# Expert token pipeline: order of the first token loads, and early placement of expert 2's transposed-token split on ScalarE and VectorE

A Trainium2 kernel in raw Bass, reviewed for correctness before it was run.

## The reference

~~~python
import numpy as np
import jax
import jax.numpy as jnp
def _softmax(x, axis=-1):
    return jax.nn.softmax(x, axis=axis)
def _gelu(x):
    return jax.nn.gelu(x, approximate=True)
def _silu(x):
    return jax.nn.silu(x)
def _sigmoid(x):
    return jax.nn.sigmoid(x)
def _layernorm(x, axis=-1, eps=1e-05):
    m = jnp.mean(x, axis=axis, keepdims=True)
    v = jnp.var(x, axis=axis, keepdims=True)
    return (x - m) / jnp.sqrt(v + eps)
def _scatter_add(tgt, idx, src, axis=0):
    return tgt.at[idx].add(src)
def _segment_sum(src, seg, n):
    return jax.ops.segment_sum(src, seg, n)
kernel_name = 'mk_gnn_ffn_d2_gnn_r8_f6a076'
def setup_inputs(seed: int=0):
    np.random.seed(seed)
    _w = jnp.asarray
    def _rec_inputs():
        import jax
        import jax.numpy as jnp
        _gk = jax.random.key(seed)
        x = -0.0002117 + 1 * jax.random.normal(jax.random.fold_in(_gk, 1), (1250, 512), jnp.float32)
        src = jax.random.randint(jax.random.fold_in(_gk, 2), (40000,), 0, 1250, jnp.int32)
        dst = jnp.minimum((1250 * jax.random.uniform(jax.random.fold_in(_gk, 3), (40000,)) ** 2.0).astype(jnp.int32), 9999)
        _o = jnp.argsort(dst, stable=True)
        src = src[_o]
        dst = dst[_o]
        return (x, src, dst)
    x, src, dst = _rec_inputs()
    def _L0_gnn_setup():
        import jax, jax.numpy as jnp
        import numpy as np
        N, E, H, D_IN, D_PRIME = (6250, 100000, 8, 512, 64)
        def _segment_softmax(scores, seg, num_segments):
            smax = jax.ops.segment_max(scores, seg, num_segments=num_segments)
            ex = jnp.exp(scores - smax[seg])
            denom = jax.ops.segment_sum(ex, seg, num_segments=num_segments)
            return ex / denom[seg]
        key = jax.random.key(seed)
        ks = jax.random.split(key, 6)
        x = jax.random.normal(ks[0], (N, D_IN), dtype=jnp.float32)
        edge_index = jax.random.randint(ks[1], (2, E), 0, N)
        Ws = jax.random.normal(ks[2], (H, D_IN, D_PRIME), dtype=jnp.float32) * 0.05
        Wb = jax.random.normal(ks[3], (H, D_PRIME), dtype=jnp.float32) * 0.05
        a_w = jax.random.normal(ks[4], (H, 2 * D_PRIME), dtype=jnp.float32) * 0.05
        a_b = jax.random.normal(ks[5], (H,), dtype=jnp.float32) * 0.05
        return dict(x=x, edge_index=edge_index, Ws=Ws, Wb=Wb, a_w=a_w, a_b=a_b)
    _L0_gnn_all = _L0_gnn_setup()
    _L0_gnn_in = {k: v for k, v in _L0_gnn_all.items() if k in ('Ws', 'Wb', 'a_w', 'a_b')}
    del _L0_gnn_all
    def _L0_ffn_setup():
        import jax, jax.numpy as jnp
        import numpy as np
        B, S, D, E, O = (1024, 256, 512, 16, 512)
        key = jax.random.key(seed)
        k_x, k_wg, k_bg, k_we, k_be = jax.random.split(key, 5)
        scale_g = 1.0 / np.sqrt(D)
        scale_e = 1.0 / np.sqrt(D)
        return {'x': jax.random.normal(k_x, (B, S, D), dtype=jnp.float32), 'Wg': jax.random.uniform(k_wg, (D, E), jnp.float32, -scale_g, scale_g), 'bg': jax.random.uniform(k_bg, (E,), jnp.float32, -scale_g, scale_g), 'We': jax.random.uniform(k_we, (E, D, O), jnp.float32, -scale_e, scale_e), 'be': jax.random.uniform(k_be, (E, O), jnp.float32, -scale_e, scale_e)}
    _L0_ffn_all = _L0_ffn_setup()
    _L0_ffn_in = {k: v for k, v in _L0_ffn_all.items() if k in ('Wg', 'bg', 'We', 'be')}
    del _L0_ffn_all
    def _L1_gnn_setup():
        import jax, jax.numpy as jnp
        import numpy as np
        N_NODES = 6250
        N_EDGES = 50000
        IN_DIM = 512
        OUT_DIM = 512
        key = jax.random.key(seed)
        k1, k2, k3, k4 = jax.random.split(key, 4)
        x = jax.random.normal(k1, (N_NODES, IN_DIM), dtype=jnp.float32)
        edge_index = jax.random.randint(k2, (2, N_EDGES), 0, N_NODES, dtype=jnp.int64)
        W = jax.random.normal(k3, (OUT_DIM, IN_DIM), dtype=jnp.float32) / np.sqrt(IN_DIM)
        b = jax.random.normal(k4, (OUT_DIM,), dtype=jnp.float32) * 0.01
        return {'x': x, 'edge_index': edge_index, 'W': W, 'b': b}
    _L1_gnn_all = _L1_gnn_setup()
    _L1_gnn_in = {k: v for k, v in _L1_gnn_all.items() if k in ('W', 'b')}
    del _L1_gnn_all
    def _L1_ffn_setup():
        import jax, jax.numpy as jnp
        import numpy as np
        B, S, H, E, F = (4, 256, 512, 8, 512)
        key = jax.random.key(seed)
        k = jax.random.split(key, 7)
        x = jax.random.normal(k[0], (B, S, H), dtype=jnp.float32)
        Wr = jax.random.normal(k[1], (H, E), dtype=jnp.float32) / np.sqrt(H)
        br = jnp.zeros((E,), dtype=jnp.float32)
        W1 = jax.random.normal(k[2], (E, H, F), dtype=jnp.float32) / np.sqrt(H)
        b1 = jnp.zeros((E, F), dtype=jnp.float32)
        W2 = jax.random.normal(k[3], (E, F, H), dtype=jnp.float32) / np.sqrt(F)
        b2 = jnp.zeros((E, H), dtype=jnp.float32)
        return {'x': x, 'Wr': Wr, 'br': br, 'W1': W1, 'b1': b1, 'W2': W2, 'b2': b2}
    _L1_ffn_all = _L1_ffn_setup()
    _L1_ffn_in = {k: v for k, v in _L1_ffn_all.items() if k in ('Wr', 'br', 'W1', 'b1', 'W2', 'b2')}
    del _L1_ffn_all
    return {'x': x, 'src': src, 'dst': dst, 'L0_gnn_Ws': _L0_gnn_in['Ws'], 'L0_gnn_Wb': _L0_gnn_in['Wb'], 'L0_gnn_a_w': _L0_gnn_in['a_w'], 'L0_gnn_a_b': _L0_gnn_in['a_b'], 'L0_ffn_Wg': _L0_ffn_in['Wg'], 'L0_ffn_bg': _L0_ffn_in['bg'], 'L0_ffn_We': _L0_ffn_in['We'], 'L0_ffn_be': _L0_ffn_in['be'], 'L1_gnn_W': _L1_gnn_in['W'], 'L1_gnn_b': _L1_gnn_in['b'], 'L1_ffn_Wr': _L1_ffn_in['Wr'], 'L1_ffn_br': _L1_ffn_in['br'], 'L1_ffn_W1': _L1_ffn_in['W1'], 'L1_ffn_b1': _L1_ffn_in['b1'], 'L1_ffn_W2': _L1_ffn_in['W2'], 'L1_ffn_b2': _L1_ffn_in['b2']}
def reference(x, src, dst, L0_gnn_Ws, L0_gnn_Wb, L0_gnn_a_w, L0_gnn_a_b, L0_ffn_Wg, L0_ffn_bg, L0_ffn_We, L0_ffn_be, L1_gnn_W, L1_gnn_b, L1_ffn_Wr, L1_ffn_br, L1_ffn_W1, L1_ffn_b1, L1_ffn_W2, L1_ffn_b2):
    import jax
    import jax.numpy as jnp
    def _L0_gnn_ref(x, edge_index, Ws, Wb, a_w, a_b):
        import jax, jax.numpy as jnp
        import numpy as np
        N, E, H, D_IN, D_PRIME = (6250, 100000, 8, 512, 64)
        def _segment_softmax(scores, seg, num_segments):
            smax = jax.ops.segment_max(scores, seg, num_segments=num_segments)
            ex = jnp.exp(scores - smax[seg])
            denom = jax.ops.segment_sum(ex, seg, num_segments=num_segments)
            return ex / denom[seg]
        v_src, v_tgt = (edge_index[0], edge_index[1])
        n = x.shape[0]
        outs = []
        for h in range(Ws.shape[0]):
            Wx = x @ Ws[h] + Wb[h]
            d = Wx.shape[-1]
            s = Wx[v_tgt] @ a_w[h, :d] + Wx[v_src] @ a_w[h, d:] + a_b[h]
            s = jax.nn.leaky_relu(s, negative_slope=0.2)
            alpha = _segment_softmax(s, v_tgt, n)
            outs.append(jax.ops.segment_sum(alpha[:, None] * Wx[v_src], v_tgt, num_segments=n))
        return jnp.stack(outs, axis=1).reshape(n, -1)
    def _L0_ffn_ref(x, Wg, bg, We, be):
        import jax, jax.numpy as jnp
        import numpy as np
        B, S, D, E, O = (1024, 256, 512, 16, 512)
        scores = jax.nn.softmax(jnp.mean(x, axis=1) @ Wg + bg, axis=-1)
        idx = jnp.argmax(scores, axis=-1)
        gate = jnp.take_along_axis(scores, idx[:, None], axis=-1)
        W_sel = We[idx]
        b_sel = be[idx]
        y = jnp.einsum('bsd,bdo->bso', x, W_sel) + b_sel[:, None, :]
        return gate[:, :, None] * y
    def _L1_gnn_ref(x, edge_index, W, b):
        import jax, jax.numpy as jnp
        import numpy as np
        N_NODES = 6250
        N_EDGES = 50000
        IN_DIM = 512
        OUT_DIM = 512
        n = x.shape[0]
        loops = jnp.arange(n, dtype=edge_index.dtype)
        row = jnp.concatenate([edge_index[0], loops])
        col = jnp.concatenate([edge_index[1], loops])
        deg = jax.ops.segment_sum(jnp.ones(row.shape[0], dtype=x.dtype), row, num_segments=n)
        dis = jax.lax.rsqrt(deg)
        norm = dis[row] * dis[col]
        h = x @ W.T + b
        out = jax.ops.segment_sum(norm[:, None] * h[row], col, num_segments=n)
        return jax.nn.relu(out)
    def _L1_ffn_ref(x, Wr, br, W1, b1, W2, b2):
        import jax, jax.numpy as jnp
        import numpy as np
        B, S, H, E, F = (4, 256, 512, 8, 512)
        b, s, h = x.shape
        xt = x.reshape(-1, h)
        logits = xt @ Wr + br
        probs = jax.nn.softmax(logits, axis=-1)
        G = jnp.max(probs, axis=-1)
        idx = jnp.argmax(probs, axis=-1)
        h1 = jax.nn.relu(jnp.einsum('nh,ehf->nef', xt, W1) + b1)
        eo = jnp.einsum('nef,efh->neh', h1, W2) + b2
        Eout = jnp.take_along_axis(eo, idx[:, None, None], axis=1)[:, 0, :]
        y = G[:, None] * Eout
        return y.reshape(b, s, h)
    edge_index = jnp.stack([src, dst])
    x = x + _L0_gnn_ref(_layernorm(x, axis=-1), edge_index, L0_gnn_Ws, L0_gnn_Wb, L0_gnn_a_w, L0_gnn_a_b)
    x = x + _L0_ffn_ref(_layernorm(x, axis=-1)[None], L0_ffn_Wg, L0_ffn_bg, L0_ffn_We, L0_ffn_be)[0]
    x = x + _L1_gnn_ref(_layernorm(x, axis=-1), edge_index, L1_gnn_W, L1_gnn_b)
    x = x + _L1_ffn_ref(_layernorm(x, axis=-1)[None], L1_ffn_Wr, L1_ffn_br, L1_ffn_W1, L1_ffn_b1, L1_ffn_W2, L1_ffn_b2)[0]
    return x
_drawn_inputs = setup_inputs
def setup_inputs(seed=0):
    import zlib
    import numpy as np
    out = dict(_drawn_inputs(seed))
    spreads = {'L1_ffn_br': (0.0, 0.1), 'L1_ffn_b1': (0.0, 0.311), 'L1_ffn_b2': (0.0, 0.1)}
    factors = {'L0_gnn_a_b': 4.349, 'L0_ffn_be': 6.353, 'L1_gnn_b': 2.976}
    for name, (base, spread) in spreads.items():
        noise = np.random.default_rng([zlib.crc32(name.encode()), seed]).standard_normal(out[name].shape)
        drawn = base * np.exp(spread * noise) if base else spread * noise
        out[name] = jnp.asarray(drawn.astype(out[name].dtype))
    for name, factor in factors.items():
        out[name] = (out[name] * factor).astype(out[name].dtype)
    return out
~~~

## The kernel before

This version passed the check below.

Parts that the change does not touch are left out, as marked.

~~~python
import math
import numpy as np
import concourse.bass as bass
from concourse import mybir
from contextlib import ExitStack
F32 = mybir.dt.float32
F16 = mybir.dt.float16
I32 = mybir.dt.int32
ALU = mybir.AluOpType
ACT = mybir.ActivationFunctionType
AX = mybir.AxisListType
P = 128
NODES, D = 1250, 512
T = (NODES + P - 1) // P
NP = T * P
LAST = NODES - (T - 1) * P
K = D // P
EDGES = 40000
CH = 3
GE = CH * P
NG = (EDGES + GE - 1) // GE
GLAST = EDGES - (NG - 1) * GE
WN = 16
NW = NP // WN
RW = WN * T
NPAIR = NG + NW - 1
LB = 8
LC = LB * CH
NB = NPAIR // LB
MAXPASS = (NG * NW + NPAIR - 1) // NPAIR
H, F = 8, 64
FE = F + 1
E0, E1 = 16, 8
S1 = 208
SPILL = E1 * S1
NO = (NODES - S1 + P - 1) // P
ROW = D + 3 + E1
FAR = 4096
WS = 256.0
RZ = 4
WARM = 8
FILL = 6
FILL_A = 24
BY_ACT = (0, 1, 2, 3, 4, 6, 7, 8, 9)
AT_VALUE, AT_WEIGH, AT_NUMER, AT_LOW = 2, 4, 6, 7
STEEP = 1e30
RX = 4
RW32 = 6
BEGIN = {1 + t: t for t in range(T)}
LIN_SLOTS = ((0,), (1, 2), (), (3, 4), (5, 6), (7,), (8, 9), (10, 11))
B_GW = max(BEGIN) + 2
B_CS = B_GW + K
B_EXP = B_CS + 3
AHEAD = 3
EPS = 1e-5
SLOPE = 0.2
def gnn_ffn_kernel(nc, x_d, src_d, dst_d, Ws_d, Wb_d, aw_d, ab_d, Wg_d, bg_d, We_d, be_d, gW_d, gb_d,
                   Wr_d, br_d, W1_d, b1_d, W2_d, b2_d, out_d):
    ctx = ExitStack()
    with ctx:
        def sb(name, shape, dt=F32):
            return ctx.enter_context(nc.sbuf_tensor(name, shape, dt))
        sems = {}
        def sem(name):
            if name not in sems:
                sems[name] = ctx.enter_context(nc.semaphore(name))
# ... lines 67 to 155 left out
        x2T, _ = carve(aux, 0, [T, 2, K, P], F16)
        xs, o = carve(aux, 0, [RX, 2, ROW])
        ids, o = carve(aux, o, [RX, 2], I32)
        token16, _ = carve(aux, 0, [T, 2, D], F16)
        Wb_bc, o = carve(aux, 2 * NP, [H, F])
# ... lines 161 to 186 left out
        NZ, NC = len(zmask), len(weighted)
# ... lines 188 to 234 left out
        b1o, at = carve(small, at, [K])
        gsum, at = carve(small, at, [RX, 2])
        gate, at = carve(small, at, [RX, 2])
        gate_ws, at = carve(small, at, [RX, 2])
        iotaM = sb("iotaM", [P, NO])
        iotaJ = sb("iotaJ", [P, NO])
# ... lines 241 to 243 left out
        bank = [ctx.enter_context(nc.psum_tensor(f"bank{i}", [P, 512], F32)) for i in range(8)]
        thr_d = nc.dram_tensor("thr_scratch", [H, NP], F32, kind="Internal").ap()
        xp_d = nc.dram_tensor("xperm_scratch", [SPILL + NO * P, ROW], F32, kind="Internal").ap()
# ... lines 247 to 249 left out
        def at_least(eng, name, value):
            if isinstance(value, int) and value <= 0:
                return
            eng.wait_ge(sem(name), value)
# ... lines 254 to 270 left out
        def acc_region(h, t):
            return bank[4 * (h % 2) + t // 3][:, (t % 3) * 2 * FE:(t % 3 + 1) * 2 * FE]
        @block.sync
        def _(sp):
            sp.wait_ge(sem("pads"), 2)
            full = (NG - 1) * GE
            for i_d, i_sb in ((src_d, src_i), (dst_d, dst_i)):
                sp.dma_start(i_sb[0:NG - 1, :], i_d[0:full].rearrange("(g e) -> g e", e=GE)).then_inc(sem("ld_edges"), 16)
                sp.dma_start(i_sb[NG - 1:NG, 0:GLAST], i_d[full:EDGES].rearrange("(g e) -> g e", g=1)).then_inc(sem("ld_edges"), 16)
            for k in range(K):
                sp.dma_start(W0[:, k, :, :], Ws_d[:, k * P:(k + 1) * P, :].rearrange("h p f -> p h f")).then_inc(sem("ld_w0"), 16)
            sp.dma_start(Wb_bc, Wb_d.partition_broadcast(P)).then_inc(sem("ld_x"), 16)
            sp.dma_start(ab_bc, ab_d.partition_broadcast(P)).then_inc(sem("ld_x"), 16)
            sp.wait_ge(sem("pads"), 3)
            sp.dma_start(x[:, 0:T - 1, :], x_d[0:(T - 1) * P, :].rearrange("(t p) d -> p t d", p=P)).then_inc(sem("ld_x"), 16)
            sp.dma_start(x[0:LAST, T - 1, :], x_d[(T - 1) * P:NODES, :]).then_inc(sem("ld_x"), 16)
            sp.dma_start(gW, gW_d.rearrange("(k p) i -> p k i", p=P)).then_inc(sem("ld_gw"), 16)
            for dst, src in ((gb_bc[:, :], gb_d.partition_broadcast(P)),
                             (Wg[:, :, :], Wg_d.rearrange("(k p) e -> p k e", p=P)),
                             (Wr[:, :, :], Wr_d.rearrange("(k p) e -> p k e", p=P)),
                             (bg[:, :], bg_d.rearrange("(a e) -> a e", a=1)),
                             (br_bc[:, :], br_d.partition_broadcast(P)),
                             (b1_nat[:, :], b1_d.rearrange("e (k p) -> (e k) p", p=P))):
                sp.dma_start(dst, src).then_inc(sem("ld_w1"), 16)
            sp.wait_ge(sem("zero_set"), 1)
            sp.dma_start(xp_d.rearrange("(j p) d -> p j d", p=P),
                         zero[:, 0:1, :].to_broadcast([P, SPILL // P + NO, ROW])).then_inc(sem("xp_zeroed"), 16)
            sp.wait_ge(sem("thrT_ready"), 3)
            sp.dma_start(thr_d, thrT[0:H, :]).then_inc(sem("thr_out"), 16)
            sp.wait_ge(sem("thr_out"), 16)
            for h in range(H):
                if h >= 2:
                    sp.wait_ge(sem("cz_made"), T * (h - 1))
                sp.dma_start(thr_bc[:, h % 2, :], thr_d[h, :].partition_broadcast(P)).then_inc(sem(f"thr_ld{h % 2}"), 16)
            sp.wait_ge(sem("gate_idx"), 1)
            e = sp.value_load(gidx[0:1, 0:1], min_val=0, max_val=E0 - 1)
            for k in range(K):
                sp.dma_start(We32[:, k, :], We_d[bass.ds(e, 1), k * P:(k + 1) * P, :].rearrange("a p o -> (a p) o")).then_inc(sem(f"ld_we{k}"), 16)
            sp.dma_start(be_bc[:, :], be_d[bass.ds(e, 1), :].rearrange("a o -> (a o)").partition_broadcast(P)).then_inc(sem("ld_be"), 16)
            def load_weights(e):
                r = e % RW32
                for l, w_d in enumerate((W1_d, W2_d)):
                    sp.dma_start(W32[r][:, l, :, :], w_d[e].rearrange("(k p) f -> p k f", p=P)).then_inc(sem(f"ld_w32_{r}"), 16)
            for k in range(K):
                sp.wait_ge(sem(f"ld_we{k}"), 16)
            for e in range(3):
                load_weights(e)
            sp.wait_ge(sem("b2_zeroed"), 1)
            for q in (0, 32):
                sp.dma_start(b2_nat[q:q + E1, :], b2_d).then_inc(sem("ld_b2"), 16)
            sp.wait_ge(sem("scattered"), 16 * T)
            sp.wait_ge(sem("xs_psum"), 2)
            def load_tokens(e):
                sp.dma_start(xs[:, e % RX, :, :], xp_d[e * S1:e * S1 + 2 * P, :].rearrange("(j p) d -> p j d", p=P)).then_inc(sem(f"ld_xs{e % RX}"), 16)
            for e in range(RX):
                load_tokens(e)
            sp.wait_ge(sem("agg_done"), T)
            for e in range(3, RW32):
                load_weights(e)
            for e in range(2, E1):
                if e + RW32 - 3 < E1 and e >= 3:
                    sp.wait_ge(sem("w_lo0"), e - 2)
                    sp.wait_ge(sem("w_lo1"), e - 2)
                    load_weights(e + RW32 - 3)
                if e + 2 in range(RX, E1):
                    sp.wait_ge(sem(f"put{(e + 2) % RX}"), 32 * ((e + 2) // RX))
                    load_tokens(e + 2)
            for r in range(RX):
                sp.wait_ge(sem(f"put{r}"), 32 * (E1 // RX))
            n = sp.value_load(nspill[0:1, 0:1], min_val=0, max_val=NO)
            sp.sem_inc(sem("o_done"), 1)
            with sp.If(n > 0):
                sp.wait_ge(sem("o_scattered"), 16 * T)
                with sp.Fori(0, n) as i:
                    sp.wait_ge(sem("o_done"), i + 1)
                    sp.sem_inc(sem("sp_step"), 1)
                    e = sp.value_load(te[0:1, bass.ds(i, 1)], min_val=0, max_val=E1 - 1)
                    sp.dma_start(W32[0][:, 0, :, :], W1_d[bass.ds(e, 1), :, :].rearrange("a (k p) f -> p (a k) f", p=P)).then_inc(sem("o_ld"), 16)
                    sp.dma_start(W32[0][:, 1, :, :], W2_d[bass.ds(e, 1), :, :].rearrange("a (k p) f -> p (a k) f", p=P)).then_inc(sem("o_ld"), 16)
                    sp.dma_start(gb_bc[:, :], b2_d[bass.ds(e, 1), :].rearrange("a o -> (a o)").partition_broadcast(P)).then_inc(sem("o_ld"), 16)
                    sp.dma_start(xs[:, 0, 0, :], xp_d[bass.ds(i * P + SPILL, P), :]).then_inc(sem("o_ld"), 16)
                sp.wait_ge(sem("o_done"), n + 1)
                sp.sem_inc(sem("sp_step"), 1)
        @block.gpsimd
        def _(g):
            nc.gpsimd.memset(src_i[96:NG, :], 0).then_inc(sem("pads"), 1)
            nc.gpsimd.memset(dst_i[96:NG, :], NP).then_inc(sem("pads"), 1)
            nc.gpsimd.memset(x[96:P, T - 1, :], 0.0).then_inc(sem("pads"), 1)
            g.wait_ge(sem("pads"), 3)
            nc.gpsimd.memset(a_blk, 0.0).then_inc(sem("a_zeroed"), 1)
            nc.gpsimd.memset(ones[:, :], 1.0).then_inc(sem("pc"), 1)
            nc.gpsimd.memset(ident[:, :], 0.0).then_inc(sem("pc"), 1)
            g.wait_ge(sem("pc"), 2)
            nc.gpsimd.affine_select(out=tri[:, :], in_=ones[:, :], compare_op=ALU.is_gt, fill=0.0,
                                    base=0, pattern=[[1, P]], channel_multiplier=-1)
            nc.gpsimd.affine_select(out=ident[:, :], in_=ident[:, :], compare_op=ALU.not_equal, fill=1.0,
                                    base=0, pattern=[[-1, P]], channel_multiplier=1).then_inc(sem("pc"), 1)
            kw = dict(allow_small_or_imprecise_dtypes=True, channel_multiplier=0)
            nc.gpsimd.iota(iotaK, [[1, NPAIR]], base=0, **kw)
            nc.gpsimd.iota(iota_lo, [[1, P]], base=0, **kw)
            nc.gpsimd.memset(ones16, 1.0)
            nc.gpsimd.iota(iota_q, [[1, RW]], base=1, **kw).then_inc(sem("consts"), 1)
            nc.gpsimd.memset(zero[:, 0, :], 0.0).then_inc(sem("zero_set"), 1)
            nc.gpsimd.iota(iota8[:, :], [[1, E1]], base=-99, **kw)
            nc.gpsimd.iota(iota16[:, :], [[1, E0]], base=-99, **kw)
            nc.gpsimd.iota(iotaM[:, :], [[P, NO]], base=S1, **kw)
            nc.gpsimd.iota(iotaJ[:, :], [[1, NO]], base=0, **kw)
            nc.gpsimd.affine_select(out=valid[:, :], in_=ones[:, 0:1], compare_op=ALU.is_gt, fill=0.0,
                                    base=LAST, pattern=[[0, 1]], channel_multiplier=-1)
# ... lines 380 to 399 left out
            def put(e):
                g.wait_ge(sem("res_made"), 2 * (e + 1))
                r = e % RX
                for j, m in enumerate((P, S1 - P)):
                    nc.gpsimd.indirect_dma_start(out_d, bass.IndirectOffsetOnAxis(ap=ids[0:m, r, j:j + 1], axis=0),
# ... lines 405 to 438 left out
        def _(a):
# ... lines 440 to 506 left out
            for b in range(NB):
                if b in BEGIN:
                    ln_sqrt(BEGIN[b])
                def middle(k):
                    if k == 1 and b - 1 in BEGIN:
                        t = BEGIN[b - 1]
                        ln_norm(t, x[:, t, :], xh_ring[:, t % 2, :])
                    if k == LB - 3 and b + 1 < NB:
                        at.append(targets(mybir.EngineType.Activation, (b + 1) * LB))
                    if b == B_EXP and k % 2 == 0:
                        exponential(k // 2)
                    if b == B_EXP + 1 and k == 1:
                        act(sd[0:1, 0:1], zero16[0:1, 0:1], ACT.Sigmoid)
                    if k == 3 and b - 1 in BEGIN:
                        t = BEGIN[b - 1]
                        if t >= 2:
# ... lines 523 to 563 left out
            for h in range(H):
                a.wait_ge(sem(f"thr_ld{h % 2}"), 16 * (h // 2 + 1))
                for m in range(len(BY_ACT)):
                    mask(h, m)
                    if m == 4 and h + 1 < H:
                        hi(h + 1)
            def degree(s):
# ... lines 571 to 627 left out
                    a.wait_ge(sem("token_lo"), t - 1)
                for dst in (xh_ring[:, t % 2, :], token16[:, t, 0, :]):
                    ins = act(dst, x[:, t, :], ACT.Identity, bias=row[:, t, D:D + 1], scale=row[:, t, D + 1:D + 2])
                ins.then_inc(sem("token_hi"), 1)
            relu(0)
            ln_sqrt(3 * T)
            relu(1)
            for t in range(T - 1):
                rows_copy(t)
                if t + 2 < T:
                    ln_sqrt(3 * T + t + 1)
                    token_rows(t)
                    relu(t + 2)
            token_rows(T - 2)
            rows_copy(T - 1)
            ln_sqrt(4 * T - 1)
            token_rows(T - 1)
            def rows(e):
                r = e % RX
                a.wait_ge(sem(f"ld_xs{r}"), 16 * (e // RX + 1))
                a.wait_ge(sem("xs_psum"), 2 * e)
                for j in range(2):
                    act(xh_ring[:, j, :], xs[:, r, j, 0:D], ACT.Identity, bias=xs[:, r, j, D:D + 1],
                        scale=xs[:, r, j, D + 1:D + 2]).then_inc(sem("xs_normed"), 1)
            def gates(e):
                r = e % RX
                for j in range(2):
                    lg_x = xs[:, r, j, D + 3:ROW]
                    act(lg_x, lg_x, ACT.Exp, accum_out=gsum[:, r, j:j + 1]).then_inc(sem("gates_summed"), 1)
            def x_hi(e):
                if e >= 2:
                    a.wait_ge(sem("m1_done"), 2 * (e - 1))
                for q in range(2):
                    a.wait_ge(sem("xs_psum"), 2 * e + q + 1)
                    act(xT16[:, e % 2, 0, 2 * q:2 * q + 2, :], token_bank(e, q)[:, 0:2 * S1].rearrange("p (k m) -> p k m", k=2),
                        ACT.Copy).then_inc(sem("x_hi"), 1)
            def hidden(e):
                for q in range(2):
                    i = 2 * e + q
                    a.wait_ge(sem("m1_done"), i + 1)
                    if i >= 2:
                        a.wait_ge(sem("h_lo16"), i - 1)
                    for b in range(2):
                        f = 2 * q + b
                        act(h32[:, q, b, :], bank[2 + q][:, b * S1:(b + 1) * S1], ACT.Relu,
                            bias=b1T[:, e, f:f + 1], scale=1.0 / WS).then_inc(sem("h32_made"), 1)
            x_hi(0)
            w_hi(1, 0)
            hidden(0)
            w_hi(1, 1)
            rows(1)
            x_hi(1)
            rows(2)
            w_hi(2, 0)
            for e in range(3):
                gates(e)
            for e in range(E1):
                if e + 1 < E1:
                    hidden(e + 1)
                if e + 2 < E1:
                    x_hi(e + 2)
                if e + 3 < E1:
                    w_hi(e + 3, 0)
                    rows(e + 3)
                    gates(e + 3)
                if e + 2 < E1:
                    w_hi(e + 2, 1)
            n = a.value_load(nspill[0:1, 0:1], min_val=0, max_val=NO)
            with a.If(n > 0):
                with a.Fori(0, n) as i:
                    a.wait_ge(sem("o_ld"), 64 * i + 64)
                    a.sem_inc(sem("act_step"), 1)
                    act(xs[:, 0, 0, D + 3:ROW], xs[:, 0, 0, D + 3:ROW], ACT.Exp, accum_out=gsum[:, 0, 0:1]).then_inc(sem("o_summed"), 1)
                    a.wait_ge(sem("o_xT_psum"), i + 1)
                    a.sem_inc(sem("act_step"), 1)
                    act(xT_ring[:, 0, :, :], bank[0][:, :].rearrange("p (k m) -> p k m", k=K), ACT.Copy).then_inc(sem("o_xT"), 1)
                    a.wait_ge(sem("o_m1"), i + 1)
                    a.sem_inc(sem("act_step"), 1)
                    for f in range(K):
                        act(xT_ring[:, 1, f, :], bank[2][:, f * P:(f + 1) * P], ACT.Relu, bias=b1o[:, f:f + 1]).then_inc(sem("o_hT"), 1)
        @block.vector
        def _(v):
            V = nc.vector
            count = [0]
            def link(ins):
                count[0] += 1
                ins.then_inc(sem("dve"), 1)
                v.wait_ge(sem("dve"), count[0])
            def ln_stats(n, xt, keep=None):
                i = n % 2
                m = mv[:, i, :] if keep is None else keep
                link(V.bn_stats(st[:, i, :], xt))
                link(V.bn_aggr(m, st[:, i, :]))
                V.tensor_scalar(ve[:, i:i + 1], m[:, 1:2], EPS, None, ALU.add).then_inc(sem("ln_var"), 1)
            def ln_norm(n, xt, dst, keep=None):
                i = n % 2
                m, r = (mv[:, i, 0:1], rs[:, i:i + 1]) if keep is None else (keep[:, 0:1], keep[:, 1:2])
                v.wait_ge(sem("ln_sd"), n + 1)
                link(V.reciprocal(r, sd[:, i:i + 1]))
                if n >= 2:
                    v.wait_ge(sem("xt_psum"), n - 1)
                V.tensor_scalar(dst, xt, m, r, ALU.subtract, ALU.mult).then_inc(sem("xh_made"), 1)
            def ln_scale(n):
                i = n % 2
                v.wait_ge(sem("ln_sd"), n + 1)
                link(V.reciprocal(rs[:, i:i + 1], sd[:, i:i + 1]))
                V.scalar_tensor_tensor(nm[:, i:i + 1], mv[:, i, 0:1], -1.0, rs[:, i:i + 1], ALU.mult, ALU.mult).then_inc(sem("ln_rs"), 1)
            def xT_low(n, b, xt16):
                v.wait_ge(sem("xT_hi"), n + 1)
                V.tensor_tensor(xt16[:, 1, :, :], b[:, :].rearrange("p (k m) -> p k m", k=K), xt16[:, 0, :, :],
                                ALU.subtract).then_inc(sem("xT_ready"), 1)
            V.memset(zero16[:, :], 0.0).then_inc(sem("zero16_set"), 1)
            V.memset(C2, 0.0).then_inc(sem("C_zeroed"), 1)
            v.wait_ge(sem("ld_edges"), 64)
# ... lines 742 to 837 left out
            for b in range(NB):
# ... lines 839 to 847 left out
                if b == NB - 1:
                    last_onehots(b)
                elif b:
                    half_onehots(b, 0)
                    if b - 4 in BEGIN:
# ... lines 853 to 908 left out
            for h in range(H):
                v.wait_ge(sem(f"thr_ld{h % 2}"), 16 * (h // 2 + 1))
                for s in range(T):
# ... lines 912 to 922 left out
                    else:
                        V.scalar_tensor_tensor(weighted[i % NC], thr_bc[:, h % 2, :], sc[:, s, H + h:H + h + 1],
                                               C[:, s, :], ALU.is_le, ALU.mult).then_inc(sem("cz_made"), 1)
                    if s == AT_VALUE and h + 1 < H:
                        value(h + 1)
                    if s == AT_WEIGH and h:
                        weigh(h - 1)
                    if s == AT_NUMER and h:
                        numer(h - 1)
                    if s == AT_LOW and h + 1 < H:
                        low(h + 1)
            weigh(H - 1)
# ... lines 935 to 1058 left out
                V.tensor_tensor(token16[:, t, 1, :], xh_ring[:, t % 2, :], token16[:, t, 0, :], ALU.subtract).then_inc(sem("token_lo"), 1)
            for t in range(T):
                v.wait_ge(sem("x4_made"), t + 1)
                ln_stats(3 * T + t, x[:, t, :], row[:, t, D:D + 2])
                if t >= 1:
                    logits(t - 1)
                row_offsets(t)
                if t >= 1:
                    place(t - 1)
                if 1 <= t < T - 1:
                    token_low(t - 1)
            logits(T - 1)
            token_low(T - 2)
            token_low(T - 1)
            place(T - 1)
            def x_lo(e):
                for q in range(2):
                    v.wait_ge(sem("x_hi"), 2 * e + q + 1)
                    V.tensor_tensor(xT16[:, e % 2, 1, 2 * q:2 * q + 2, :], token_bank(e, q)[:, 0:2 * S1].rearrange("p (k m) -> p k m", k=2),
                                    xT16[:, e % 2, 0, 2 * q:2 * q + 2, :], ALU.subtract).then_inc(sem("x_lo"), 1)
            x_lo(0)
            v.wait_ge(sem("total_psum"), 1)
            link(V.tensor_tensor(cmp_, iotaM[:, :].unsqueeze(1).to_broadcast([P, E1, NO]), bc(bank[0][:, 0:E1], [P, E1, NO]), ALU.is_lt))
            link(V.tensor_reduce(tl, cmp_, AX.X, ALU.add))
            link(V.tensor_tensor_scan(cum, ones[:, 0:E1], tl, 0.0, ALU.mult, ALU.add))
            link(V.tensor_tensor(tcmp, bc(iotaJ[:, :], [P, NO, E1 - 1]), cum[:, 0:E1 - 1].unsqueeze(1).to_broadcast([P, NO, E1 - 1]), ALU.is_ge))
            link(V.tensor_reduce(te_f, tcmp, AX.X, ALU.add))
            V.tensor_copy(te, te_f)
            V.tensor_copy(nspill[0:1, :], cum[0:1, E1 - 1:E1]).then_inc(sem("te_ready"), 1)
            split_w(1, 0)
            def names(e):
                r = e % RX
                v.wait_ge(sem(f"ld_xs{r}"), 16 * (e // RX + 1))
                V.tensor_scalar(ids[:, r, :], xs[:, r, :, D + 2], float(FAR), None, ALU.add).then_inc(sem("ids_made"), 1)
            def h_split(e):
                if e >= 2:
                    v.wait_ge(sem("m2_done"), 2 * (e - 1))
                for q in range(2):
                    f = slice(2 * q, 2 * q + 2)
                    v.wait_ge(sem("h32_made"), 4 * e + 2 * q + 2)
                    link(V.tensor_copy(hT16[:, e % 2, 0, f, :], h32[:, q, :, :]))
                    V.tensor_tensor(hT16[:, e % 2, 1, f, :], h32[:, q, :, :], hT16[:, e % 2, 0, f, :], ALU.subtract).then_inc(sem("h_lo16"), 1)
            def result(e):
                r = e % RX
                at_least(v, "xs_normed", 2 * e)
                v.wait_ge(sem("gates_summed"), 2 * (e + 1))
                link(V.tensor_scalar(gate[:, r, :], gsum[:, r, :], WS, None, ALU.mult))
                link(V.reciprocal(gate_ws[:, r, :], gate[:, r, :]))
                for j, m in enumerate((P, S1 - P)):
                    v.wait_ge(sem("m2_done"), 2 * e + j + 1)
                    V.scalar_tensor_tensor(xs[0:m, r, j, 0:D], bank[4 + 2 * (e % 2) + j][0:m, :], gate_ws[0:m, r, j:j + 1],
                                           xs[0:m, r, j, 0:D], ALU.mult, ALU.add).then_inc(sem("res_made"), 1)
            h_split(0)
            split_w(1, 1)
            names(0)
            names(1)
            x_lo(1)
            names(2)
            split_w(2, 0)
            for e in range(E1):
                if e + 1 < E1:
                    h_split(e + 1)
                if e + 2 < E1:
                    x_lo(e + 2)
                if e + 3 < E1:
                    split_w(e + 3, 0)
                    names(e + 3)
                result(e)
                if e + 2 < E1:
                    split_w(e + 2, 1)
            n = v.value_load(nspill[0:1, 0:1], min_val=0, max_val=NO)
            with v.If(n > 0):
                link(V.tensor_tensor(base, cum, tl, ALU.subtract))
                link(V.tensor_scalar(base, base, float(P), float(SPILL - S1), ALU.mult, ALU.add))
                link(V.tensor_tensor(eq, oh, base.unsqueeze(1).to_broadcast([P, T, E1]), ALU.mult))
                link(V.tensor_reduce(first, eq, AX.X, ALU.add))
                link(V.tensor_scalar(over, rank, float(S1), float(FAR), ALU.is_lt, ALU.mult))
                link(V.tensor_tensor(first, first, over, ALU.add))
                V.tensor_tensor(pos, first, rank, ALU.add).then_inc(sem("o_pos"), 1)
                with v.Fori(0, n) as i:
                    v.wait_ge(sem("o_ld"), 64 * i + 64)
                    v.sem_inc(sem("dve_step"), 1)
                    e = v.value_load(te[0:1, bass.ds(i, 1)], min_val=0, max_val=E1 - 1)
                    V.tensor_copy(b1o, b1T[:, bass.ds(e, 1), :].rearrange("p a k -> p (a k)"))
                    V.tensor_scalar(ids[:, 0, 0:1], xs[:, 0, 0, D + 2:D + 3], float(FAR), None, ALU.add)
                    V.tensor_scalar(xh_ring[:, 0, :], xs[:, 0, 0, 0:D], xs[:, 0, 0, D + 1:D + 2], xs[:, 0, 0, D:D + 1],
                                    ALU.mult, ALU.add).then_inc(sem("o_rows"), 1)
                    v.wait_ge(sem("o_rows"), 3 * i + 1)
                    v.sem_inc(sem("dve_step"), 1)
                    v.wait_ge(sem("o_summed"), i + 1)
                    v.sem_inc(sem("dve_step"), 1)
                    V.reciprocal(gate[:, 0, 0:1], gsum[:, 0, 0:1]).then_inc(sem("o_rows"), 1)
                    v.wait_ge(sem("o_rows"), 3 * i + 2)
                    v.sem_inc(sem("dve_step"), 1)
                    V.scalar_tensor_tensor(xs[:, 0, 0, 0:D], gb_bc[:, :], gate[:, 0, 0:1],
                                           xs[:, 0, 0, 0:D], ALU.mult, ALU.add).then_inc(sem("o_rows"), 1)
                    v.wait_ge(sem("o_rows"), 3 * i + 3)
                    v.sem_inc(sem("dve_step"), 1)
                    v.wait_ge(sem("o_m2"), i + 1)
                    v.sem_inc(sem("dve_step"), 1)
                    V.scalar_tensor_tensor(xs[:, 0, 0, 0:D], bank[4][:, :], gate[:, 0, 0:1],
                                           xs[:, 0, 0, 0:D], ALU.mult, ALU.add).then_inc(sem("o_res"), 1)
        @block.tensor
        def _(pe):
            mm = nc.tensor.matmul
            def transposes(src, b, name):
                for k in range(K):
                    ins = nc.tensor.transpose(b[:, k * P:(k + 1) * P], src[:, k * P:(k + 1) * P], ident[:, :])
                ins.then_inc(sem(name), 1)
            def tile_T(n, src, b):
                pe.wait_ge(sem("xh_made"), n + 1)
                if n >= 2:
                    pe.wait_ge(sem("xT_ready"), n - 1)
                transposes(src, b, "xt_psum")
            def linear(lhs, rhs, out, name=None):
                for k in range(K):
                    ins = mm(out, lhs[:, k, :], rhs(k), start=k == 0, stop=k == K - 1)
                if name:
                    ins.then_inc(sem(name), 1)
            PASSES = ((0, 0), (1, 0), (0, 1))
            def linear16(xt16, w16, out, name):
                for i, (xp, wp) in enumerate(PASSES):
                    for k in range(K):
                        ins = mm(out, xt16[:, xp, k, :], w16[:, wp, k, :], start=i == 0 and k == 0, stop=i == 2 and k == K - 1)
                ins.then_inc(sem(name), 1)
            pe.wait_ge(sem("pc"), 3)
# ... lines 1185 to 1242 left out
            def merge(base, k, at):
                if not isinstance(base, int):
                    pe.wait_ge(sem("written"), base + k - 1)
                ins = mm(count_bank(base, k)[:, 0:RW].rearrange("p (d s) -> p s d", s=T), ident16[:, :], counts_at(at[k], k),
                         start=False, stop=True)
                if isinstance(base, int) and base + k > 1:
                    ins.wait_op(sem("written"), base + k - 1, "sem-ge")
                ins.then_inc(sem("counted"), 1)
# ... lines 1251 to 1264 left out
            def between(b, k):
                if b - 2 in BEGIN:
                    for j in LIN_SLOTS[k]:
                        lin_a(BEGIN[b - 2], j)
                if k == 2 and b - 1 in BEGIN:
                    t = BEGIN[b - 1]
                    if t >= 1:
                        pe.wait_ge(sem("xT_ready"), t)
                    tile_T(t, xh_ring[:, t % 2, :], bank[6])
                if b == 0 and k < K:
                    weights_of(k)
                if b == 0 and k == K:
                    score_bias()
                if k == LB - 2:
# ... lines 1279 to 1298 left out
            for b in range(NB):
                for k in range(LB):
                    merge(b * LB, k, at)
                    if k + 1 < LB:
                        count(b * LB, b % 2, k + 1)
                    elif b + 1 < NB:
                        at = later
                        count((b + 1) * LB, (b + 1) % 2, 0)
                    if k == LB - 3 and b + 1 < NB:
                        later = targets(mybir.EngineType.PE, (b + 1) * LB)
                    between(b, k)
# ... lines 1310 to 1322 left out
            for h in range(H):
# ... lines 1324 to 1329 left out
                for s in range(T):
                    i = h * T + s
                    pe.wait_ge(sem("cz_made"), i + 1)
                    for t in range(T):
                        for part in range(2):
                            ins = mm(acc_region(h, t), weighted[i % NC][:, t * P:(t + 1) * P],
                                     VP[:, s, part, h, :, :].rearrange("p b f -> p (b f)"), start=False,
                                     stop=s == T - 1 and part == 1 and (t % 3 == 2 or t == T - 1))
                    ins.then_inc(sem("cz_used"), 1)
                pe.wait_ge(sem("cz_used"), (h + 1) * T)
                pe.sem_inc(sem("acc_done"), 1)
            def all_edges(t):
                if t >= 2:
                    pe.wait_ge(sem("U_used"), t - 1)
                for g2 in range(2):
                    for s in range(T):
                        for part in range(2):
                            ins = mm(bank[2 * (t % 2) + g2][:, 0:4 * FE].rearrange("p (h f) -> p h f", f=FE), C[:, s, t * P:(t + 1) * P],
                                     VP[:, s, part, 4 * g2:4 * g2 + 4, 1, :], start=s == 0 and part == 0,
                                     stop=s == T - 1 and part == 1)
                ins.then_inc(sem("U_done"), 1)
            pe.wait_ge(sem("raw_made"), 4 * (H - 1))
# ... lines 1352 to 1388 left out
            for k in range(K):
# ... lines 1390 to 1394 left out
                for t in range(2):
                    for xp in range(2):
                        mm(bank[2 + t][:, :], x2T[:, t, xp, k, :], We[:, 0, k, :], start=k == 0 and xp == 0, stop=False)
                pe.wait_ge(sem("weight_lo"), 2 + K + k + 1)
                for t in range(2):
# ... lines 1400 to 1413 left out
            def agg(t, s0, s1):
                if t >= 2 and s0 == 0:
                    pe.wait_ge(sem("relu_made"), t - 1)
                for s in range(s0, s1):
                    if t == 0:
                        pe.wait_ge(sem("h_lo"), s + 1)
                    for part in range(2):
                        ins = mm(bank[6 + t % 2][:, :], C[:, s, t * P:(t + 1) * P], hp[:, s, part, :],
                                 start=s == 0 and part == 0, stop=s == T - 1 and part == 1)
                if s1 == T:
                    ins.then_inc(sem("agg_done"), 1)
# ... lines 1425 to 1443 left out
            def pick(t, q):
                pe.wait_ge(sem("token_lo"), t + 1)
                pe.wait_ge(sem("sel_made"), t + 1)
                for kk in range(2):
                    k = 2 * q + kk
                    for part in range(2):
                        ins = mm(bank[6 + q][:, kk * S1:(kk + 1) * S1], token16[:, t, part, k * P:(k + 1) * P], sel[:, t, :],
                                 start=False, stop=t == T - 1 and kk == 1 and part == 1)
                return ins
            def pick_both(t):
# ... lines 1454 to 1485 left out
            def token_T(e):
                pe.wait_ge(sem("xs_normed"), 2 * e)
                for q in range(2):
                    pe.wait_ge(sem("x_lo"), 2 * (e - 1) + q + 1)
                    for kk in range(2):
                        k = 2 * q + kk
# ... lines 1492 to 1495 left out
            PARTS = ((0, 0), (1, 0), (0, 1))
            def m1(e):
                pe.wait_ge(sem("w_lo0"), e + 1)
                pe.wait_ge(sem("x_lo"), 2 * e + 2)
                for q in range(2):
                    if e:
# ... lines 1502 to 1508 left out
            def m1_first():
# ... lines 1510 to 1512 left out
                for xq in range(2):
                    pe.wait_ge(sem("x_lo"), xq + 1)
                    for f in range(K):
                        for k in (2 * xq, 2 * xq + 1):
                            for n, (wp, xp) in enumerate(PARTS):
                                ins = mm(bank[2 + f // 2][:, f % 2 * S1:(f % 2 + 1) * S1], W16[0][0][:, wp, k, f * P:(f + 1) * P],
                                         xT16[:, 0, xp, k, :], start=False, stop=k == K - 1 and f % 2 == 1 and n == 2)
                        if xq and f % 2:
                            ins.then_inc(sem("m1_done"), 1)
            def m2(e, blocks=(0, 1)):
# ... lines 1523 to 1567 left out
_INS = ['x', 'src', 'dst', 'L0_gnn_Ws', 'L0_gnn_Wb', 'L0_gnn_a_w', 'L0_gnn_a_b', 'L0_ffn_Wg', 'L0_ffn_bg',
        'L0_ffn_We', 'L0_ffn_be', 'L1_gnn_W', 'L1_gnn_b', 'L1_ffn_Wr', 'L1_ffn_br', 'L1_ffn_W1', 'L1_ffn_b1',
        'L1_ffn_W2', 'L1_ffn_b2']
def kernel(**inputs):
# ... lines 1572 to 1575 left out
    for name in _INS:
        a = np.ascontiguousarray(inputs[name])
        arrays[f"in_{name}"] = a
        args.append(nc.dram_tensor(f"in_{name}", a.shape, mybir.dt.from_np(a.dtype), kind="ExternalInput").ap())
    args.append(nc.dram_tensor("out", (NODES, D), F32, kind="ExternalOutput").ap())
# ... lines 1581 to 1584 left out
~~~

## The change

The change shortens the start of the last expert FFN. Expert 0's transposed tokens come straight from the selection matmuls, so its row tile is needed late; the loads of experts 1 and 2 go first on the queue. ScalarE makes the high half of expert 2's transposed tokens before the hidden activations of expert 1, and postpones the gate exponentials of experts 0 to 2 until after them. VectorE likewise makes the low halves of experts 1 and 2 sooner, so that TensorE has its next operands ready.

~~~diff
--- before.py
+++ after.py
@@ -321,9 +321,9 @@
             sp.wait_ge(sem("scattered"), 16 * T)
             sp.wait_ge(sem("xs_psum"), 2)
             def load_tokens(e):
                 sp.dma_start(xs[:, e % RX, :, :], xp_d[e * S1:e * S1 + 2 * P, :].rearrange("(j p) d -> p j d", p=P)).then_inc(sem(f"ld_xs{e % RX}"), 16)
-            for e in range(RX):
+            for e in (1, 2, 0, 3):
                 load_tokens(e)
             sp.wait_ge(sem("agg_done"), T)
             for e in range(3, RW32):
                 load_weights(e)
@@ -678,14 +678,16 @@
             rows(1)
             x_hi(1)
             rows(2)
             w_hi(2, 0)
-            for e in range(3):
-                gates(e)
+            x_hi(2)
             for e in range(E1):
                 if e + 1 < E1:
                     hidden(e + 1)
-                if e + 2 < E1:
+                if e == 0:
+                    for i in range(3):
+                        gates(i)
+                elif e + 2 < E1:
                     x_hi(e + 2)
                 if e + 3 < E1:
                     w_hi(e + 3, 0)
                     rows(e + 3)
@@ -1109,17 +1111,17 @@
                     V.scalar_tensor_tensor(xs[0:m, r, j, 0:D], bank[4 + 2 * (e % 2) + j][0:m, :], gate_ws[0:m, r, j:j + 1],
                                            xs[0:m, r, j, 0:D], ALU.mult, ALU.add).then_inc(sem("res_made"), 1)
             h_split(0)
             split_w(1, 1)
-            names(0)
-            names(1)
             x_lo(1)
-            names(2)
+            for e in range(3):
+                names(e)
             split_w(2, 0)
+            x_lo(2)
             for e in range(E1):
                 if e + 1 < E1:
                     h_split(e + 1)
-                if e + 2 < E1:
+                if e and e + 2 < E1:
                     x_lo(e + 2)
                 if e + 3 < E1:
                     split_w(e + 3, 0)
                     names(e + 3)
~~~

## The check

The check is the build for the chip, then a run in the instruction-level simulator with its race detector on. The run must end, and the outputs must be finite and agree with the reference within bounds. The ways it can end:

A. it passes
B. a data race: two accesses to the same memory (SBUF, PSUM or DRAM) that nothing orders, a PSUM bank conflict among them
C. a semaphore race: a wait that different increments can meet, or an increment or clear that is not ordered with a wait and can change what the wait sees
D. deadlock or hang: instructions wait on each other for ever, whether the build finds the cycle, the simulator stops, or the run times out
E. NaN or inf turns up in an output or on the way
F. wrong values: finite, but they differ from the reference by more than the check allows
G. a read of memory that was never written or still holds another tile's data, or an access out of bounds
H. the build refuses the kernel: no space, an operand or instruction that the hardware rules do not allow, or a check of the builder such as low-precision accumulation
I. the chip stops the program with an error

## The review, before the run

**Load order and slot 0 of `xs` (least trusted).** `load_tokens(e)` writes `xs[:, e % RX, :, :]` and raises `ld_xs{e % RX}`. The new issue order is 1, 2, 0, 3.

The readers of slot 0 on ScalarE and VectorE in the first round are `names(0)`, `gates(0)` and `result(0)`.
- `names(0)` is safe: it has `v.wait_ge(sem(f"ld_xs{r}"), 16 * (e // RX + 1))`.
- `result(0)` is safe: it follows `names(0)` on VectorE and also waits for `gates_summed`.
- `gates(0)` runs `act(lg_x, lg_x, ACT.Exp, ...)` in place on `xs[:, 0, j, D + 3:ROW]` and contains no wait. For e >= 1 the wait sits in `rows(e)`, but `rows(0)` is never called, so ScalarE never waits on `ld_xs0` before `gates(0)`.

Before the change, load 0 was issued ahead of loads 1 and 2 on the same SP queue. `rows(1)` and `rows(2)` wait for `ld_xs1` and `ld_xs2`. The only visible cover for `gates(0)` was that a later DMA's completion on that queue implied the earlier one. The Trainium skill's DMA page says completion is not FIFO per issuing engine. With order 1, 2, 0, 3, load 0 follows both awaited loads, and that cover is gone.

Indirect paths to `gates(0)` in the new ScalarE order:
- `x_hi(2)` waits for `xs_psum` 5 and 6, which come from `token_T(2)`. That needs `xs_normed` 4 and `x_lo` 3 and 4, so `x_lo(1)`.
- `hidden(1)` waits for `m1_done` 3 and 4 and `h_lo16` 1 and 2. `m1(1)` needs `w_lo0` 2 and `x_lo` 4; `h_lo16` 2 comes from `h_split(0)`.
- VectorE now runs `h_split(0)`, `split_w(1, 1)`, `x_lo(1)`, and only then `names(0)`. Every VectorE event above precedes the `ld_xs0` wait. In the old order `names(0)` stood before `x_lo(1)`, so the new chain through `x_lo(1)` would have carried it; the change moved that too.
- Weight loads 0 to 2 were issued before the token loads. Loads 3 to 5 come after them, but `w_hi(3, 0)` follows `gates(0)`.

Nothing shown orders the DMA's write of slot 0 before ScalarE's read and rewrite of its logits. In time the load probably lands first, so the values would look right, but a race detector has no edge.

**Slots 1 and 2.** `rows(1)` and `rows(2)` wait for their own loads before `gates(1)` and `gates(2)`. Safe.

**Aliasing of `xs` with `token16`.** All four loads remain behind `scattered` and `xs_psum` 2. Order among the slots does not matter here.

**Deadlock from the earlier `x_hi(2)`.** `token_T(2)` needs `rows(2)` and `x_lo(1)`, both available. `m1(1)` needs `split_w(1, 0)` and `x_lo(1)`; `m2(0)` needs `h_split(0)`. None needs `hidden(1)`. A hang would need TensorE to run `m2(1)` before `token_T(2)`. The tail is left out, but the pipelined structure makes that unlikely.

**VectorE `x_lo(2)`.** It waits for `x_hi` 5 and 6, and ScalarE issues `w_hi(2, 0)` beforehand, so `split_w(2, 0)` cannot block it.

**Reuse of `xT16` slot 0.** `x_hi(2)` keeps `a.wait_ge(sem("m1_done"), 2)`; `x_lo(2)` inherits that through `x_hi`. Safe.

**PSUM token banks.** `token_T(e)` still waits for `x_lo` of expert e - 1 for each q. The reads and their increments are unchanged.

**Counts.** `x_hi` and `x_lo` still rise twice per expert in order 0 to 7; `gates_summed` rises in order 0, 1, 2, 3. The `e == 0` branch and `if e and e + 2 < E1` skip expert 2 exactly once. Safe.

**Numerics, shapes, build.** No operand, dtype or size changes.

A 0.11, B 0.80, C 0.01, D 0.04, E 0.01, F 0.01, G 0.01, H 0.01, I 0.00

Forecast: B

## The result

The version failed with a data race.

~~~text
RaceCondition: Single-core race (core 0)
READ(aux) without proper synchronization with prior op WRITE(aux) that updates ld_xs0 to 16, but this READ only waited on ld_xs0 >= 0. The prior op is SDMA packets on HWDGE queue of SP (qSPDynamicHW) engines 0,1,2,3,4,5,6,7,8,9,10,11,12,13,14,15 (#44 on engine 0).
Prior Instruction I-144 :  SP DMACopy out=[dt.float32@aux_set:[[5120, 128], [523, 2], [1, 523]]] in=[dt.float32@xperm_scratch_set:[[523, 128], [66944, 2], [1, 523]]] queue=qSPDynamicHW mode=Copy oob_is_err=True cce_op=AluOpType.bypass single_packet=False ant_dge_precooked=True  update:S[ld_xs0]+=16
Current Instruction I-2830 : ACT Activation out=[dt.float32@aux_set+515:[[5120, 128], [1, 8]], dt.float32@small_set+642:[[1408, 128], [1, 1]]] in=[dt.float32@aux_set+515:[[5120, 128], [1, 8]], 0, 1, 0] func=ActivationFunctionType.Exp  update:S[gates_summed]++1
~~~

## The repair

A later version passed the same check. Against the failing version:

~~~diff
--- before.py
+++ after.py
@@ -645,18 +645,20 @@
             def rows(e):
                 r = e % RX
                 a.wait_ge(sem(f"ld_xs{r}"), 16 * (e // RX + 1))
                 a.wait_ge(sem("xs_psum"), 2 * e)
                 for j in range(2):
                     act(xh_ring[:, j, :], xs[:, r, j, 0:D], ACT.Identity, bias=xs[:, r, j, D:D + 1],
                         scale=xs[:, r, j, D + 1:D + 2]).then_inc(sem("xs_normed"), 1)
             def gates(e):
                 r = e % RX
+                if e == 0:
+                    a.wait_ge(sem("ld_xs0"), 16)
                 for j in range(2):
                     lg_x = xs[:, r, j, D + 3:ROW]
                     act(lg_x, lg_x, ACT.Exp, accum_out=gsum[:, r, j:j + 1]).then_inc(sem("gates_summed"), 1)
             def x_hi(e):
                 if e >= 2:
                     a.wait_ge(sem("m1_done"), 2 * (e - 1))
                 for q in range(2):
                     a.wait_ge(sem("xs_psum"), 2 * e + q + 1)
                     act(xT16[:, e % 2, 0, 2 * q:2 * q + 2, :], token_bank(e, q)[:, 0:2 * S1].rearrange("p (k m) -> p k m", k=2),
~~~

## Why

**The fault.** In the failing version ScalarE reads and rewrites expert 0's logits in `xs` without ever having waited for the load that brings them.

`gates(e)` holds no wait of its own:

`act(lg_x, lg_x, ACT.Exp, accum_out=gsum[:, r, j:j + 1])`

For e >= 1 the wait comes earlier on the same engine, in `rows(e)`: `a.wait_ge(sem(f"ld_xs{r}"), 16 * (e // RX + 1))`. But ScalarE calls `rows(1)`, `rows(2)` and, in the loop, `rows(e + 3)`. `rows(0)` is never called, so no ScalarE line names `ld_xs0` before `gates(0)`.

**The message matches by number.** `ROW` is 512 + 3 + 8 = 523 and `xs` is carved at the start of `aux`. The write starts at `aux_set` with steps 523 and 1 and reads `xperm_scratch` from its start, which is `load_tokens(0)`. The read starts at `aux_set+515`, and 515 is `D + 3`. It covers 8 elements with `Exp` and raises `gates_summed`. That is the j = 0 trip of `gates(0)`. "Only waited on ld_xs0 >= 0" says that ScalarE had learned nothing of that load, directly or through another engine.

**What the change took away.** Two moves matter together.

- The loads were issued 0, 1, 2, 3 and are now issued 1, 2, 0, 3. ScalarE's waits on `ld_xs1` and `ld_xs2` before `gates(0)` used to concern loads issued after load 0. Now both concern loads issued before it.
- On VectorE, `names(0)`, which waits for `ld_xs0`, stood before `x_lo(1)` and now stands after it. `gates(0)` now follows `x_hi(2)` and `hidden(1)`. Their chains run through `token_T(2)` or `m1(1)` back to `x_lo(1)`. Had `names(0)` stayed ahead of `x_lo(1)`, the knowledge of `ld_xs0` would have travelled along them (not run). As written, those chains end just before the wait.

**The repair.** Two lines inside `gates`:

`if e == 0:` and `a.wait_ge(sem("ld_xs0"), 16)`

They order the full completion of load 0 before the first `Exp`. The count is exact. The next increment of `ld_xs0` comes from `load_tokens(4)`, which waits for `put0` to reach 32. `put(0)` follows `res_made`, and `result(0)` follows `gates_summed`, so no later load can meet this wait. It adds no cycle either, because SP issues load 0 after `scattered` and `xs_psum` 2, neither of which needs `gates(0)`. For e = 4 the existing wait in `rows(4)` applies.

This is a cure, since it adds the missing dependence rather than hiding it. The repair keeps the load order 1, 2, 0, 3 and every moved `x_hi`, `x_lo`, `names` and `gates` call, and it passed. Those moves therefore pass the check once the wait stands. The repair contains nothing unrelated.

**Not settled.** The earlier version passed without this wait. Queue order on SP is the likely reason the detector accepted it, but the bodies of `w_hi` and `split_w` are left out, and no run isolates the load order from the move of `names(0)`. The run stopped at the race, so whether its values would have been right is not shown.

## On a chip

Yes, it could do harm: if load 0 landed late, ScalarE would take the exponential of whatever slot 0 still held, the `token16` bytes carved over the same start of `aux`, and expert 0's gate sums would be wrong with no error. The Trainium skill's DMA page says that data has landed only once the full semaphore count has arrived and that completion is not FIFO per issuing engine, so the wait is needed there too. How often the load would actually lose that race is not shown.

## The review in hindsight

The review was right in both letter and place. The deciding step was to ask, for each reader of slot 0, which line waits on `ld_xs0`, and to notice that `gates` relies on `rows`, which is never called for expert 0. It then followed `x_hi(2)` and `hidden(1)` back to `x_lo(1)` and saw that `names(0)` had moved behind it, which closed the path through `x_lo(1)`.

One flaw is real but small. The list of indirect paths was not complete: `hidden(0)`, `x_hi(1)` and the earlier `w_hi` calls also precede `gates(0)` on ScalarE and were not worked through. The weight loads were mentioned, but the waits inside `w_hi` are in lines left out, so "Nothing shown orders" was as far as the code allowed.

## What to carry to other kernels

When a helper reads a buffer that a DMA fills but contains no wait, find the wait that covers it for every index, the first included; a sibling helper that waits for all indices but one leaves that one resting on accident. When loads on one queue are reordered, or a wait on another engine is moved past the increment that carried it, recheck every reader that had no wait of its own. Wait for the full count of the DMA's own semaphore, because a later DMA's completion on the same queue does not in general prove that an earlier one has landed.
